# A change to a kernel

A Trainium2 kernel in raw Bass. Each change is traced through the code before it is run; then its result is given, and at the end why.

## The inputs

From the reference program:

~~~python
kernel_name = 'mk_flamingo_gated_d1_seqx_r4_0a0707'
~~~

The reference program's inputs, by name, type and shape:

~~~text
x: float32 [4, 1024, 256]
ctx_768: float32 [4, 154, 192]
mask_BxS2_bk0: bool [4, 154]
g_xattn: float32 [1]
g_ffn: float32 [1]
L0_xattn_W_q: float32 [256, 512]
L0_xattn_W_k: float32 [192, 512]
L0_xattn_W_v: float32 [192, 512]
L0_xattn_W_o: float32 [512, 256]
L0_xattn_b_o: float32 [256]
L0_ffn_gate_w: float32 [32, 256]
L0_ffn_e_bias: float32 [32]
L0_ffn_up_w: float32 [32, 128, 256]
L0_ffn_down_w: float32 [32, 256, 128]
L0_ffn_shared_up_w: float32 [512, 256]
L0_ffn_shared_down_w: float32 [256, 512]
~~~

## The kernel

This version passes the check below. Parts that the changes do not touch are left out, as marked.

~~~python
from contextlib import ExitStack
import concourse.bass as bass
from concourse import mybir
F32 = mybir.dt.float32
BF16 = mybir.dt.bfloat16
I32 = mybir.dt.int32
U32 = mybir.dt.uint32
U8 = mybir.dt.uint8
ALU = mybir.AluOpType
ACT = mybir.ActivationFunctionType
AX_X = mybir.AxisListType.X
P = 128
# ... lines 13 to 16 left out
N_TOK, D = 4096, 256
NB, J = 4, 154
NH, DH, INNER = 8, 64, 512
KC, MC = D // P, INNER // P
NE, NG, GE, TOPG, TOPK = 32, 8, 4, 4, 6
NT = N_TOK // P
TB = 4
NBLK = NT // TB
# ... lines 25 to 29 left out
N_TILES = 224
N_PAIRS = N_TILES // 2
DUMMY = NE * REGION
# ... lines 33 to 51 stand in the diff
    out_tiles = out.rearrange("(t p) d -> t p d", p=P)
    rows = nc.dram_tensor("routed_rows", [DUMMY + NE * P + P, ROW], F32, kind="Internal").ap()
    parts = nc.dram_tensor("token_parts", [TOPK * N_TOK + N_TILES * P, D], F32, kind="Internal").ap()
    part_tiles = parts[0:TOPK * N_TOK, :].rearrange("(t p k) d -> t p (k d)", p=P, k=TOPK)
    with ExitStack() as ctx:
        def sb(name, shape, dt):
            return ctx.enter_context(nc.sbuf_tensor(name, shape, dt))
        def sem(name):
            return ctx.enter_context(nc.semaphore(name))
        ps = ctx.enter_context(nc.psum_tensor("ps", [P, 8, 512], F32))
        x_all = sb("x_all", [P, NT, D], F32)
        big = sb("big", [P, NB * MAP], F32)
        maps_a = [big[:, b * MAP:b * MAP + MAP_A].rearrange("p (c n) -> p c n", c=KC) for b in range(NB)]
        maps_u = [big[:, b * MAP + MAP_A:(b + 1) * MAP].rearrange("p (c n) -> p c n", c=NCH) for b in range(NB)]
        w_exp = big[:, 0:NE * 512].rearrange("p (e n) -> p e n", e=NE)
        w_shared = sb("w_shared", [P, 2048], F32)
        up_sh = w_shared[:, 0:1024].rearrange("p (c s n) -> p c s n", c=KC, s=4)
        down_sh = w_shared[:, 1024:2048].rearrange("p (s n) -> p s n", s=4)
        gate_w = sb("gate_w", [P, KC, NE], F32)
        cst = sb("cst", [P, C_ALL], F32)
        ident = cst[:, C_EYE:C_EYE + P]
# ... lines 73 to 81 left out
        tanh_g = sb("tanh_g", [P, 2], F32)
# ... lines 83 to 90 left out
        mv2 = sb("mv2", [P, TB, 2], F32)
        rstd2 = sb("rstd2", [P, TB], F32)
        x_n1 = sb("x_n1", [P, 2, D], F32)
        x1t = sb("x1t", [P, KC, P], F32)
# ... lines 95 to 114 stand in the diff
        exp_l = sb("exp_l", [P, TB, NE], F32)
# ... lines 116 to 122 left out
        best_f = sb("best_f", [P, TB, 8], F32)
# ... lines 124 to 133 left out
        total = sb("total", [P, TB], F32)
        slot_e = sb("slot_e", [P, TB, NE], F32)
        slot_f = sb("slot_f", [P, TB, TOPK], F32)
        slots = sb("slots", [P, NT, TOPK], U32)
# ... lines 138 to 142 left out
        pair_w = sb("pair_w", [P, 4, 4, 2], F32)
# ... lines 144 to 165 left out
        s_wq = sem("query_output_weights_loaded")
# ... lines 167 to 173 stand in the diff
        s_wqc = sem("query_weights_centred")
# ... lines 175 to 181 left out
        s_x1t = sem("normed_1_t")
        s_sc = sem("scores_psum")
        s_max = sem("max_ready")
        s_exp = sem("exp_ready")
# ... lines 186 to 193 stand in the diff
        s_x2p = sem("normed_2_t_psum")
        s_x2t = sem("normed_2_t")
        s_up = sem("shared_hidden_psum")
        s_relu = sem("shared_relu")
        s_h = sem("shared_hidden")
        s_dn = sem("shared_out_psum")
# ... lines 200 to 205 stand in the diff
        s_rk = sem("rank_psum")
        s_rkr = sem("rank_taken")
# ... lines 208 to 221 left out
        s_ere = sem("expert_relu")
# ... lines 223 to 236 stand in the diff
                if b == 0:
# ... lines 238 to 260 left out
        def _(sp):
            for dst, src in ((wk, w_k), (ctx_s, ctx_t), (wv, w_v)):
                sp.dma_start(dst, src).then_inc(s_wk, 16)
            for dst, src in ((wq, w_q), (wo, w_o)):
                sp.dma_start(dst, src).then_inc(s_wq, 16)
            for i in range(4):
                sp.dma_start(x_all[:, 8 * i:8 * i + 8, :], x_tiles[:, 8 * i:8 * i + 8, :]).then_inc(s_x[i], 16)
            sp.dma_start(w_shared[:], w_sh).then_inc(s_sh, 16)
# ... lines 269 to 278 stand in the diff
                sp.load(regs[q % 4], end_i[0:1, 4 * q:4 * q + 4])
                for j in range(4):
                    at = sp.snap(regs[q % 4][j], min_val=0, max_val=DUMMY)
                    sp.dma_start(rows[bass.ds(at, P), :], pad_row[:]).then_inc(s_zf, 16)
            for i in range(2):
# ... lines 284 to 290 stand in the diff
                if p >= 6:
                    sp.wait_ge(s_xtp, p - 5)
                    sp.wait_ge(s_pick, (p - 6) // 2 + 1)
                for j in range(2):
                    at = sp.snap(regs[p // 2 % 4][p % 2 * 2 + j], min_val=0, max_val=DUMMY + NE * P)
                    sp.dma_start(ring[:, p % 6, j, :], rows[bass.ds(at, P), :]).then_inc(s_ld[p % 6], 16)
            def load_parts(t):
                if t % (NT // NSEG) == 0:
# ... lines 299 to 308 stand in the diff
                    load_parts(PART_LOAD[p])
            sp.wait_ge(s_edn, N_PAIRS)
            for i in range(4):
                sp.wait_ge(s_ys[i], 32 * (N_PAIRS // 4))
            for t in range(N_EARLY, NT):
                sp.dma_start(sums[:, t - N_EARLY, :, :].rearrange("p k d -> p (k d)"),
                             part_tiles[t]).then_inc(s_pl2[t - N_EARLY], 16)
            sp.wait_ge(s_st, 16 * NT)
        @block.gpsimd
        def _(pool):
# ... lines 319 to 337 left out
            def normalise(T):
                pool.wait_ge(s_rs, T + 1)
                p3 = prob[:, T % 2, 0:HJ].rearrange("p (h j) -> p h j", h=NH)
                nc.gpsimd.tensor_tensor(p3, p3, rsum[:, T % 2, :].unsqueeze(2).broadcast_to([P, NH, J]),
                                        ALU.mult).then_inc(s_pn, 1)
            def scatter(t):
                b = t // TB
# ... lines 345 to 351 stand in the diff
                    scatter(T - 10)
# ... lines 353 to 360 stand in the diff
        @block.scalar
        def _(act):
            A = nc.scalar
            act.dma_start(gates[:, 0:1], g_xattn.partition_broadcast(P)).then_inc(s_const, 16)
            act.dma_start(gates[:, 1:2], g_ffn.partition_broadcast(P)).then_inc(s_const, 16)
            act.dma_start(cst[:], consts).then_inc(s_const, 16)
# ... lines 367 to 395 left out
            def exps(T, q):
                act.wait_ge(s_max, 3 * T + q + 1)
                if q == 0 and T >= 2:
                    act.wait_ge(s_ptp, 3 * T - 3)
                for i in range(BANK_H[q]):
                    h = BANK_0[q] + i
                    ins = A.activation(prob[:, T % 2, h * J:(h + 1) * J], ps[:, q, i * J:(i + 1) * J], ACT.Exp,
                                       bias=nmax[:, T % 2, h:h + 1], accum_out=esum[:, T % 2, h:h + 1])
# ... lines 404 to 432 stand in the diff
                if b >= 1:
                    act.wait_ge(s_sel, b)
                A.activation(exp_l[:, :, :].rearrange("p t e -> p (t e)"), ps[:, 5, 0:P], ACT.Exp, scale=-1.0).then_inc(s_le, 1)
            save_x1t(0)
            for T in range(NT + 1):
                if T % 4 == 3 and T >= 7:
                    logits_exp((T - 7) // 4)
                if T + 1 < NT:
# ... lines 441 to 446 stand in the diff
                    save_prob_t(T - 1, 2)
# ... lines 448 to 467 stand in the diff
                    act.wait_ge(s_eup, p - 1)
                A.activation(xt[:, p % 2, :], ps[:, p % 2, :], ACT.Copy).then_inc(s_xts, 1)
            def square(p):
# ... lines 471 to 487 stand in the diff
            save_rows_t(0)
            for p in range(N_PAIRS + 1):
                if p + 1 < N_PAIRS:
                    save_rows_t(p + 1)
                if p < N_PAIRS:
# ... lines 493 to 498 stand in the diff
                if p in PART_LOAD:
                    store(PART_LOAD[p])
# ... lines 501 to 503 left out
        def _(dve):
# ... lines 505 to 566 left out
            def norm_in(T):
                if T >= 2:
                    dve.wait_ge(s_x1p, T - 1)
                V.tensor_scalar(x_n1[:, T % 2, 1:D], x_all[:, T, 1:D], mv1[:, T, 0:1], rstd1[:, T:T + 1],
                                ALU.subtract, ALU.mult).then_inc(s_xn1, 1)
            def maxima(T, q):
                dve.wait_ge(s_sc, 3 * T + q + 1)
                h, n = BANK_0[q], BANK_H[q]
                V.tensor_reduce(nmax[:, T % 2, h:h + n], ps[:, q, 0:n * J].rearrange("p (a j) -> p a j", a=n),
                                op=ALU.max, axis=AX_X, negate=True).then_inc(s_max, 1)
# ... lines 577 to 587 stand in the diff
                dve.drain()
                V.bn_stats(st2[:], x_all[:, T, :])
                dve.drain()
                V.bn_aggr(mv2[:, T % TB, :], st2[:])
# ... lines 592 to 612 stand in the diff
                V.tensor_scalar(score[:], exp_l[:], 1.0, None, ALU.add)
# ... lines 614 to 648 left out
            def router_select(b):
# ... lines 650 to 655 left out
                V.tensor_copy(best_f[:], best_i[:])
                dve.drain()
# ... lines 658 to 669 stand in the diff
                V.tensor_reduce(w, picked[:], op=ALU.add, axis=AX_X)
                dve.drain()
                V.tensor_reduce(total[:], w, op=ALU.add, axis=AX_X)
                dve.drain()
                V.tensor_scalar(total[:], total[:], 1e-20, None, ALU.add)
                dve.drain()
                V.reciprocal(total[:], total[:])
# ... lines 677 to 683 stand in the diff
                V.tensor_tensor(slot_e[:], ps[:, 5, 0:P].rearrange("p (t e) -> p t e", t=TB),
                                base_e.unsqueeze(1).broadcast_to([P, TB, NE]), ALU.add).then_inc(s_rkr, 1)
            def router_slots(b):
# ... lines 687 to 695 left out
                V.tensor_copy(slots[:, TB * b:TB * b + TB, :], slot_f[:]).then_inc(s_slot, 1)
            norm_in(0)
            norm_in(1)
# ... lines 699 to 706 stand in the diff
                    maxima(T, 0)
                if T + 2 < NT:
                    norm_in(T + 2)
# ... lines 710 to 717 stand in the diff
                    router_groups((T - 7) // 4)
                if T % 4 == 0 and T >= 8:
                    router_select((T - 8) // 4)
                if T < NT:
# ... lines 722 to 735 stand in the diff
            dve.wait_ge(s_cnt, 1)
            V.tensor_tensor(end_i[:], ps[0:1, 4, 256:256 + NE], base_e[0:1, :], ALU.add).then_inc(s_end, 1)
# ... lines 738 to 741 left out
            V.tensor_copy(tiles_c, tiles_i)
# ... lines 743 to 750 stand in the diff
            V.tensor_tensor(excl[:], cum[:], tiles_f[:, 0:1], ALU.subtract)
# ... lines 752 to 756 left out
            V.scalar_tensor_tensor(inside, iota_t, cum[:], inside, ALU.is_lt, ALU.mult).then_inc(s_pst, 1)
# ... lines 758 to 760 left out
            V.tensor_copy(exp_b[:], ps[:, 5, 256:256 + N_TILES])
# ... lines 762 to 770 stand in the diff
                    if q >= 4:
                        dve.wait_ge(s_ys[p % 4], 32 * ((p - 8) // 4 + 1))
# ... lines 773 to 782 left out
                V.tensor_tensor(place[:, q % 4, :], pair_w[:, q % 4, :, 1], to_spill[:], ALU.add).then_inc(s_pick, 1)
            def relu(p):
                dve.wait_ge(s_eup, p + 1)
# ... lines 786 to 794 stand in the diff
                V.tensor_tensor(x_all[:, t, :], x_all[:, t, :], g[:, 2, :], ALU.add)
# ... lines 796 to 810 stand in the diff
                V.tensor_tensor(g[:, 0, :], g[:, 0, :], g[:, 1, :], ALU.add)
# ... lines 812 to 815 left out
                V.tensor_tensor(x_all[:, t, :], ps[:, t % 4, 0:D], x_all[:, t, :], ALU.add).then_inc(s_fin, 1)
        @block.tensor
        def _(pe):
            M = nc.tensor.matmul
# ... lines 820 to 854 left out
            def normed_1_t(T):
                pe.wait_ge(s_xn1, T + 1)
# ... lines 857 to 863 stand in the diff
                pe.wait_ge(s_x1t, T + 1)
                if T % (NT // NB) == 0:
                    pe.wait_ge(s_mfix, b + 1)
                for q, nh in enumerate(BANK_H):
                    if T >= 1:
                        pe.wait_ge(s_exp, 3 * T - 2 + q)
                    n = slice(BANK_0[q] * J, (BANK_0[q] + nh) * J)
                    for c in range(KC):
                        ins = M(ps[:, q, 0:nh * J], x1t[:, c, :], maps_a[b][:, c, n], start=c == 0, stop=c == KC - 1,
                                skip_group_check=True)
                    ins.then_inc(s_sc, 1)
            def probs_t(T, g):
# ... lines 876 to 887 stand in the diff
                ins.then_inc(s_ptp, 1)
            def attn_out(T):
                b = T // (NT // NB)
# ... lines 891 to 928 stand in the diff
                M(o, tri_bf[:], sel[:], start=True, stop=False, skip_group_check=True)
                M(o, ones_bf[:], live.unsqueeze(1).broadcast_to([P, TB, NE]), start=False, stop=False, skip_group_check=True)
                for i in range(TB - 1):
# ... lines 932 to 992 stand in the diff
# ... lines 993 to 995 left out
                if T % 4 == 2 and T >= 6:
# ... lines 997 to 1038 stand in the diff
                    for c in range(KC):
# ... lines 1040 to 1044 left out
            def expert_up(p):
                if p % 2 == 0:
# ... lines 1047 to 1053 stand in the diff
                        ins = M(ps[:, 2 + p % 2, j * P:(j + 1) * P], xt[:, p % 2, j * 256 + c * P:j * 256 + (c + 1) * P],
# ... lines 1055 to 1057 left out
            def hidden_t(p):
                pe.wait_ge(s_ere, p + 1)
# ... lines 1060 to 1073 stand in the diff
                            w_exp[:, bass.ds(e, 1), 256:512].rearrange("p a n -> p (a n)"),
                            start=True, stop=True, skip_group_check=True)
                ins.then_inc(s_edn, 1)
            rows_t(0)
            for p in range(N_PAIRS + 1):
# ... lines 1079 to 1082 left out
                if p >= 1:
# ... lines 1084 to 1089 stand in the diff
                    pe.wait_ge(s_fin, t - 3)
# ... lines 1091 to 1095 left out
def kernel(x, ctx_768, mask_BxS2_bk0, g_xattn, g_ffn, L0_xattn_W_q, L0_xattn_W_k, L0_xattn_W_v, L0_xattn_W_o,
# ... lines 1097 to 1109 left out
    up, down = np.asarray(L0_ffn_up_w), np.asarray(L0_ffn_down_w)
# ... lines 1111 to 1148 left out
~~~

## The check

Each version is built for the chip and then run in the instruction-level simulator with its race detector on. The run must end, and the outputs must be finite and agree with the reference within bounds. A version can fail by a data race, a semaphore race, a deadlock, NaN or inf, wrong values, a read of memory that it has not written, or a refusal by the build. The simulator fills memory that was never written with NaN and refuses most reads of bytes that still belong to an earlier tile.

## Change 1, to the kernel above

~~~diff
--- before.py
+++ after.py
@@ -33,19 +33,20 @@
 WIN = P + 2 * J + P
 MAP_A, MAP_U = KC * HJ, NCH * D
 MAP = MAP_A + MAP_U
-EARLY = 19
+EARLY_1 = 19
 AV = [(m, c) for m in range(MC) for c in range(NCH) if c * P < (2 * m + 2) * J and (c + 1) * P > 2 * m * J]
 C_EYE, C_IOTA, C_BASE, C_TRI, C_CUM, C_TILE, C_EXP, C_SEG, C_PAD, C_DST = 0, 128, 160, 192, 320, 448, 672, 673, 674, 675
 C_ALL = C_DST + TB * TOPK
 R_ID, R_W, R_TO, R_BASE, ROW = D, D + TOPK, D + 2 * TOPK, D + 3 * TOPK, D + 3 * TOPK + 2
-NOW = 3
-X2T_BUF = (0, 1, 0, 1, 2, 3, 4, 0)
+EARLY_2 = 29
+GAP = 5
 NSEG = 4
 ROW_0 = DUMMY - TOPK * N_TOK
 DONE = [-(-((TOPK * P * (NT // NSEG) * (g + 1) + NE * (P - 1)) // P) // 2) for g in range(NSEG - 1)]
 PART_LOAD = {50: 0, 53: 1, 56: 2, 59: 3, 62: 4, 65: 5, 68: 6, 71: 7, 74: 8, 77: 9, 80: 10, 83: 11, 86: 12, 89: 13, 92: 14,
              95: 15, 98: 16, 100: 17, 102: 18, 104: 19, 106: 20, 108: 21, 110: 22, 111: 23}
 N_EARLY = len(PART_LOAD)
+SHARED_STEP = {2 + 4 * i: i for i in range(8 * (NBLK - GAP))}
 def flamingo_block(nc, x, ctx_t, mask, g_xattn, g_ffn, w_q, w_k, w_v, w_o, b_o, gate_t, e_bias,
                    w_sh, w_moe, consts, out):
     x_tiles = x.rearrange("(t p) d -> p t d", p=P)
@@ -95,20 +96,26 @@
         x_n2 = sb("x_n2", [P, 8, ROW], F32)
         mid = sb("mid", [P, 12 * ROW + 2 * 1024], F32)
         ring = mid[:, 0:12 * ROW].rearrange("p (r j d) -> p r j d", r=6, j=2)
-        x2t = [mid[:, a:a + 1024].rearrange("p (c n) -> p c n", c=KC)
-               for a in (12 * ROW, 12 * ROW + 1024, 0, 1024, 2048)]
         hid = sb("hid", [P, 2, 4, TB * P], F32)
+        h_late = hid[:, 1, :, :]
+        h_odd = big[:, NE * 512:NE * 512 + 4 * TB * P].rearrange("p (s n) -> p s n", s=4)
+        h_shared = [h_late, h_odd, h_late, h_odd] + [h_late] * 4
+        x_n2b = big[:, NE * 512 + 4 * TB * P:NE * 512 + 4 * TB * P + TB * ROW].rearrange("p (t d) -> p t d", t=TB)
+        hid_0 = hid[:, 0, :, :].rearrange("p s n -> p (s n)")
         att = sb("att", [P, 3 * NCH * P], F32)
         prob = att[:, 0:2 * NCH * P].rearrange("p (r n) -> p r n", r=2)
         prob_t = att[:, 2 * NCH * P:3 * NCH * P]
         xt = att[:, 0:1024].rearrange("p (r n) -> p r n", r=2)
         h_tok = att[:, 1024:1536].rearrange("p (r n) -> p r n", r=2)
         h_t = att[:, 1536:2048].rearrange("p (r n) -> p r n", r=2)
+        x2t = [a.rearrange("p (c n) -> p c n", c=KC) for a in (
+            hid_0[:, 0:1024], hid_0[:, 1024:2048], mid[:, 0:1024], mid[:, 1024:2048], mid[:, 2048:3072],
+            mid[:, 12 * ROW:12 * ROW + 1024], mid[:, 12 * ROW + 1024:12 * ROW + 2048], att[:, 2560:3584])]
         y_sb = hid[:, 0, :, :]
         sums = big[:, 0:8 * TOPK * D].rearrange("p (r k d) -> p r k d", r=8, k=TOPK)
         parts_sb = [a.rearrange("p (k d) -> p k d", k=TOPK) for a in (
             big[:, NE * 512:NE * 512 + TOPK * D], big[:, NE * 512 + TOPK * D:NE * 512 + 2 * TOPK * D],
-            x_n2[:, :, :].rearrange("p t d -> p (t d)")[:, 0:TOPK * D], mid[:, 12 * ROW:12 * ROW + TOPK * D])]
+            x_n2[:, :, :].rearrange("p t d -> p (t d)")[:, 0:TOPK * D])]
         nmax = sb("nmax", [P, 2, NH], F32)
         esum = sb("esum", [P, 2, NH], F32)
         rsum = sb("rsum", [P, 2, NH], F32)
@@ -167,7 +174,7 @@
         s_const = sem("constants_loaded")
         s_mrow = sem("mask_row_loaded")
         s_sh = sem("shared_weights_loaded")
-        s_we = [sem(f"expert_weights_loaded_{i}") for i in range(2)]
+        s_we = [sem(f"expert_weights_loaded_{i}") for i in range(3)]
         s_clr = sem("buffers_cleared")
         s_ready = sem("constants_ready")
         s_tanh = sem("tanh_ready")
@@ -186,8 +193,7 @@
         s_rs = sem("sum_inverted")
         s_pn = sem("prob_ready")
         s_ptp = sem("prob_t_psum")
-        s_pta = sem("prob_t_by_act")
-        s_ptv = sem("prob_t_by_dve")
+        s_pt = sem("prob_t")
         s_av = sem("attn_out_psum")
         s_x1 = sem("residual_ready")
         s_xn2 = sem("normed_2")
@@ -200,6 +206,7 @@
         s_acc = sem("shared_added")
         s_dn2 = sem("late_shared_out_psum")
         s_acc2 = sem("late_shared_added")
+        s_spare = sem("spare_rows_cleared")
         s_lg = sem("logits_psum")
         s_le = sem("logits_exp")
         s_sel = sem("selection_ready")
@@ -223,14 +230,18 @@
         s_ehp = sem("expert_hidden_t_psum")
         s_eht = sem("expert_hidden_t")
         s_edn = sem("expert_out_psum")
-        s_ey = sem("expert_out")
+        s_ey = [sem(f"expert_out_{j}") for j in range(2)]
         s_pick = sem("row_weights_ready")
         s_ys = [sem(f"expert_out_scattered_{i}") for i in range(4)]
-        s_pl = [sem(f"parts_loaded_{i}") for i in range(4)]
+        s_pl = [sem(f"parts_loaded_{i}") for i in range(3)]
         s_pl2 = [sem(f"late_parts_loaded_{i}") for i in range(8)]
         s_pp = sem("parts_psum")
         s_fin = sem("tile_finished")
         s_st = sem("output_stored")
+        def normed(t):
+            return x_n2[:, t % 8, :] if t < NT - TB else x_n2b[:, t % TB, :]
+        def normed_blk(b):
+            return x_n2[:, TB * (b % 2):TB * (b % 2) + TB, :] if b < NBLK - 1 else x_n2b
         block = ctx.enter_context(nc.Block())
         def map_groups():
             for b in range(NB):
@@ -269,10 +280,9 @@
             sp.wait_ge(s_ready, 1)
             sp.dma_start(rows[DUMMY:DUMMY + NE * P, :].rearrange("(t p) d -> p t d", p=P),
                          pad_row[:].unsqueeze(1).broadcast_to([P, NE, ROW])).then_inc(s_zf, 16)
-            sp.wait_ge(s_av, 16)
-            sp.dma_start(w_exp[:, 0:EARLY, :], w_moe[:, 0:EARLY, :]).then_inc(s_we[0], 16)
-            sp.wait_ge(s_av, 32)
-            sp.dma_start(w_exp[:, EARLY:NE, :], w_moe[:, EARLY:NE, :]).then_inc(s_we[1], 16)
+            for i, (a, b, tiles) in enumerate(((0, EARLY_1, 16), (EARLY_1, EARLY_2, 24), (EARLY_2, NE, 32))):
+                sp.wait_ge(s_av, tiles)
+                sp.dma_start(w_exp[:, a:b, :], w_moe[:, a:b, :]).then_inc(s_we[i], 16)
             sp.wait_ge(s_end, 1)
             regs = [[sp.alloc_register(f"sp_row_{i}_{j}") for j in range(4)] for i in range(4)]
             for q in range(NE // 4):
@@ -284,7 +294,7 @@
                 sp.wait_ge(s_sca[i], 16 * 24 * 4)
             sp.wait_ge(s_zf, 16 * (NE + 1))
             sp.wait_ge(s_row, 1)
-            sp.wait_ge(s_up, 28)
+            sp.wait_ge(s_up, 4 * GAP)
             def load_rows(p):
                 if p % 2 == 0:
                     sp.load(regs[p // 2 % 4], row_i[0:1, 2 * p:2 * p + 4])
@@ -299,10 +309,10 @@
                     for i in range(4):
                         sp.wait_ge(s_ys[i], 32 * -(-(DONE[t // (NT // NSEG)] - i) // 4))
                 if t == 0:
-                    sp.wait_ge(s_up, 32)
-                if t >= 4:
-                    sp.wait_ge(s_fin, t - 3)
-                sp.dma_start(parts_sb[t % 4].rearrange("p k d -> p (k d)"), part_tiles[t]).then_inc(s_pl[t % 4], 16)
+                    sp.wait_ge(s_dn, 2 * GAP)
+                if t >= 3:
+                    sp.wait_ge(s_fin, t - 2)
+                sp.dma_start(parts_sb[t % 3].rearrange("p k d -> p (k d)"), part_tiles[t]).then_inc(s_pl[t % 3], 16)
             for p in range(N_PAIRS):
                 load_rows(p)
                 if p in PART_LOAD:
@@ -345,7 +355,7 @@
                 pool.wait_ge(s_slot, b + 1)
                 for k in range(TOPK):
                     nc.gpsimd.indirect_dma_start(
-                        rows, bass.IndirectOffsetOnAxis(ap=slots[:, t, k:k + 1], axis=0), x_n2[:, t % 8, :], None
+                        rows, bass.IndirectOffsetOnAxis(ap=slots[:, t, k:k + 1], axis=0), normed(t), None
                     ).then_inc(s_sca[b % 2], 16)
             for T in range(NT + 10):
                 if T >= 10:
@@ -353,8 +363,8 @@
                 if T < NT:
                     normalise(T)
             for p in range(N_PAIRS):
-                pool.wait_ge(s_ey, p + 1)
                 for j in range(2):
+                    pool.wait_ge(s_ey[j], p + 1)
                     nc.gpsimd.indirect_dma_start(
                         parts, bass.IndirectOffsetOnAxis(ap=place[:, p // 2 % 4, p % 2 * 2 + j:p % 2 * 2 + j + 1], axis=0),
                         y_sb[:, p % 4, j * D:(j + 1) * D], None).then_inc(s_ys[p % 4], 16)
@@ -404,29 +414,36 @@
                 ins.then_inc(s_exp, 1)
             def save_x1t(T):
                 act.wait_ge(s_x1p, T + 1)
-                A.activation(x1t[:, :, :].rearrange("p c n -> p (c n)"), ps[:, 5, 0:256], ACT.Copy).then_inc(s_x1t, 1)
+                A.activation(x1t[:, :, :].rearrange("p c n -> p (c n)"), ps[:, 6, 0:256], ACT.Copy).then_inc(s_x1t, 1)
             def save_prob_t(T, g):
                 act.wait_ge(s_ptp, 3 * T + g + 1)
                 if g == 0 and T >= 1:
                     act.wait_ge(s_av, T)
-                n = 512 if g == 0 else 256
-                A.activation(prob_t[:, 512 * g:512 * g + n], ps[:, 3, 0:n], ACT.Copy).then_inc(s_pta, 1)
-            def hidden(b, s):
-                act.wait_ge(s_up, 4 * b + s + 1)
-                if s == 0 and 2 <= b <= NOW + 1:
-                    act.wait_ge(s_dn, 4 * (b - 1))
-                if s == 0 and b > NOW + 1:
-                    act.wait_ge(s_dn2, 2 * (b - NOW - 1))
-                A.activation(hid[:, b % 2, s, :], ps[:, 6 if b < NOW else s, :], ACT.Relu).then_inc(s_relu, 1)
+                n = 256 if g == 2 else 512
+                A.activation(prob_t[:, 512 * g:512 * g + n], ps[:, 3 + g % 2, 0:n], ACT.Copy).then_inc(s_pt, 1)
+            def hidden(i, s):
+                act.wait_ge(s_up, 4 * i + s + 1)
+                if s == 0 and i >= 2:
+                    act.wait_ge(s_dn, 2 * (i if i == GAP else i - 1))
+                h = h_shared[i][:, s, :]
+                A.activation(h, ps[:, s, :], ACT.Relu).then_inc(s_relu, 1)
                 act.drain()
-                A.activation(hid[:, b % 2, s, :], hid[:, b % 2, s, :], ACT.Square).then_inc(s_h, 1)
+                A.activation(h, h, ACT.Square).then_inc(s_h, 1)
+            def hidden_late(i, s):
+                act.wait_ge(s_up, 4 * i + s + 1)
+                if s == 0 and i == GAP:
+                    act.wait_ge(s_dn, 2 * GAP)
+                if s == 0 and i > GAP:
+                    act.wait_ge(s_dn2, 4 * (i - GAP))
+                h = h_late[:, s, :]
+                A.activation(h, ps[:, 4, :], ACT.Relu).then_inc(s_relu, 1)
+                act.drain()
+                A.activation(h, h, ACT.Square).then_inc(s_h, 1)
             def save_x2t(b, j):
                 act.wait_ge(s_x2p, 2 * b + j + 1)
-                if j == 0 and b in (2, 3, 7):
-                    act.wait_ge(s_up, 12 if b == 7 else 4 * (b - 1))
-                if j == 0 and b >= 2:
-                    act.wait_ge(s_lg, b - 1)
-                A.activation(x2t[X2T_BUF[b]][:, :, 256 * j:256 * j + 256].rearrange("p c (t n) -> p c t n", t=2),
+                if b == NBLK - 1:
+                    act.wait_ge(s_av, NT)
+                A.activation(x2t[b][:, :, 256 * j:256 * j + 256].rearrange("p c (t n) -> p c t n", t=2),
                              ps[:, 5, :].rearrange("p (t c n) -> p c t n", t=2, c=KC), ACT.Copy).then_inc(s_x2t, 1)
             def logits_exp(b):
                 act.wait_ge(s_lg, b + 1)
@@ -441,6 +458,7 @@
                     save_x1t(T + 1)
                 if T >= 1:
                     save_prob_t(T - 1, 0)
+                    save_prob_t(T - 1, 1)
                 if T % 4 == 2 and T >= 6:
                     save_x2t((T - 6) // 4, 0)
                 if T >= 1:
@@ -448,20 +466,20 @@
                 if T % 4 == 2 and T >= 6:
                     save_x2t((T - 6) // 4, 1)
                 if T < NT:
-                    exps(T, 0)
-                if 7 <= T < 7 + 4 * NOW:
-                    hidden((T - 7) // 4, (T - 7) % 4)
-                if T < NT:
-                    exps(T, 1)
-                    exps(T, 2)
+                    for q in range(3):
+                        exps(T, q)
             for s in range(4):
-                hidden(NOW, s)
+                hidden(0, s)
             save_x2t(7, 0)
+            hidden(1, 0)
             save_x2t(7, 1)
+            hidden(1, 1)
             logits_exp(7)
-            for b in range(NOW + 1, NBLK):
+            hidden(1, 2)
+            hidden(1, 3)
+            for i in range(2, GAP):
                 for s in range(4):
-                    hidden(b, s)
+                    hidden(i, s)
             def save_rows_t(p):
                 act.wait_ge(s_xtp, p + 1)
                 if p >= 2:
@@ -471,17 +489,15 @@
                 act.wait_ge(s_ehp, p + 1)
                 if p >= 2:
                     act.wait_ge(s_edn, p - 1)
-                A.activation(h_t[:, p % 2, :], ps[:, 4 + p % 2, 0:256], ACT.Square).then_inc(s_eht, 1)
+                A.activation(h_t[:, p % 2, :], ps[:, 2 + p % 2, 256:512], ACT.Square).then_inc(s_eht, 1)
             def save_out(p):
                 act.wait_ge(s_edn, p + 1)
                 if p % 2 == 0:
                     act.wait_ge(s_pick, p // 2 + 1)
                 if p >= 4:
                     act.wait_ge(s_ys[p % 4], 32 * (p // 4))
-                for j in range(2):
-                    ins = A.activation(y_sb[:, p % 4, j * D:(j + 1) * D], ps[:, 6 + p % 2, j * D:(j + 1) * D], ACT.Copy,
-                                       scale=pair_w[:, p // 2 % 4, p % 2 * 2 + j, 0:1])
-                ins.then_inc(s_ey, 1)
+                A.activation(y_sb[:, p % 4, 0:D], ps[:, 6 + p % 2, 0:D], ACT.Copy,
+                             scale=pair_w[:, p // 2 % 4, p % 2 * 2, 0:1]).then_inc(s_ey[0], 1)
             def store(t):
                 act.wait_ge(s_fin, t + 1)
                 act.dma_start(out_tiles[t], x_all[:, t, :]).then_inc(s_st, 16)
@@ -493,6 +509,8 @@
                     square(p)
                 if p >= 1:
                     save_out(p - 1)
+                if p in SHARED_STEP and SHARED_STEP[p] % 8 < 4:
+                    hidden_late(GAP + SHARED_STEP[p] // 8, SHARED_STEP[p] % 8)
                 if p - 3 in PART_LOAD:
                     store(PART_LOAD[p - 3])
             for p in range(N_PAIRS - 2, N_PAIRS):
@@ -577,11 +595,6 @@
             def invert(T):
                 dve.wait_ge(s_exp, 3 * T + 3)
                 V.reciprocal(rsum[:, T % 2, :], esum[:, T % 2, :]).then_inc(s_rs, 1)
-            def save_prob_t(T):
-                dve.wait_ge(s_ptp, 3 * T + 2)
-                if T >= 1:
-                    dve.wait_ge(s_av, T)
-                V.tensor_copy(prob_t[:, 512:1024], ps[:, 4, :]).then_inc(s_ptv, 1)
             def residual(T):
                 dve.wait_ge(s_av, T + 1)
                 V.tensor_tensor(x_all[:, T, :], ps[:, 7, 0:D], x_all[:, T, :], ALU.add).then_inc(s_x1, 1)
@@ -592,21 +605,21 @@
             def norm_out(b):
                 dve.drain()
                 newton(mv2[:, :, 1], rstd2[:], nwt[:, 0, 0:TB], nwt[:, 1, 0:TB], nwt[:, 2, 0:TB])
-                if b >= 2:
+                if 2 <= b < NBLK - 1:
                     dve.wait_ge(s_x2p, 2 * (b - 1))
                     dve.wait_ge(s_sca[b % 2], 16 * 24 * (b // 2))
                 for i in range(TB):
                     T = TB * b + i
-                    V.tensor_scalar(x_n2[:, T % 8, 0:D], x_all[:, T, :], mv2[:, i, 0:1], rstd2[:, i:i + 1],
+                    V.tensor_scalar(normed(T)[:, 0:D], x_all[:, T, :], mv2[:, i, 0:1], rstd2[:, i:i + 1],
                                     ALU.subtract, ALU.mult).then_inc(s_xn2, 1)
-            def add_shared(t):
-                dve.wait_ge(s_dn, t + 1)
-                V.scalar_tensor_tensor(x_all[:, t, :], ps[:, 6, 0:D], tanh_g[:, 1:2], x_all[:, t, :],
-                                       ALU.mult, ALU.add).then_inc(s_acc, 1)
-            def add_late(b, h):
-                dve.wait_ge(s_dn2, 2 * (b - NOW) + h + 1)
-                x2 = x_all[:, TB * b + 2 * h:TB * b + 2 * h + 2, :].rearrange("p t d -> p (t d)")
-                V.scalar_tensor_tensor(x2, ps[:, 6 + h, :], tanh_g[:, 1:2], x2, ALU.mult, ALU.add).then_inc(s_acc2, 1)
+            def add_shared(i, h):
+                dve.wait_ge(s_dn, 2 * i + h + 1)
+                x2 = x_all[:, TB * i + 2 * h:TB * i + 2 * h + 2, :].rearrange("p t d -> p (t d)")
+                V.scalar_tensor_tensor(x2, ps[:, 6 + h, :], tanh_g[:, 1:2], x2, ALU.mult, ALU.add).then_inc(s_acc, 1)
+            def add_late(t):
+                dve.wait_ge(s_dn2, t - TB * GAP + 1)
+                V.scalar_tensor_tensor(x_all[:, t, :], ps[:, 5, t % 2 * D:(t % 2 + 1) * D], tanh_g[:, 1:2], x_all[:, t, :],
+                                       ALU.mult, ALU.add).then_inc(s_acc2, 1)
             first, other, low, chosen = [grp[:, i, :, :] for i in range(4)]
             def router_groups(b):
                 dve.wait_ge(s_le, b + 1)
@@ -658,12 +671,12 @@
                 V.tensor_tensor(hot[:], iota_e.unsqueeze(1).unsqueeze(1).broadcast_to([P, TB, TOPK, NE]),
                                 best_f[:, :, 0:TOPK].unsqueeze(3).broadcast_to([P, TB, TOPK, NE]), ALU.is_equal)
                 dve.drain()
-                V.tensor_copy(x_n2[:, TB * (b % 2):TB * (b % 2) + TB, R_ID:R_ID + TOPK], best_f[:, :, 0:TOPK])
+                V.tensor_copy(normed_blk(b)[:, :, R_ID:R_ID + TOPK], best_f[:, :, 0:TOPK])
                 V.tensor_reduce(sel[:], hot[:].rearrange("p t k e -> p t e k"), op=ALU.max, axis=AX_X).then_inc(s_sel, 1)
             def router_weights(b):
-                r = slice(TB * (b % 2), TB * (b % 2) + TB)
+                r = normed_blk(b)
                 w = weight[:]
-                V.tensor_scalar(x_n2[:, r, R_TO:R_TO + TOPK], cst[:, C_DST:C_DST + TB * TOPK].rearrange("p (t k) -> p t k", t=TB),
+                V.tensor_scalar(r[:, :, R_TO:R_TO + TOPK], cst[:, C_DST:C_DST + TB * TOPK].rearrange("p (t k) -> p t k", t=TB),
                                 float(TB * b * P * TOPK), None, ALU.add)
                 V.tensor_tensor(picked[:], hot[:], score[:].unsqueeze(2).broadcast_to([P, TB, TOPK, NE]), ALU.mult)
                 dve.drain()
@@ -677,7 +690,7 @@
                 dve.drain()
                 V.tensor_scalar(total[:], total[:], tanh_g[:, 1:2], ROUTED_SCALE, ALU.mult, ALU.mult)
                 dve.drain()
-                V.tensor_tensor(x_n2[:, r, R_W:R_W + TOPK], w, total[:].unsqueeze(2).broadcast_to([P, TB, TOPK]), ALU.mult)
+                V.tensor_tensor(r[:, :, R_W:R_W + TOPK], w, total[:].unsqueeze(2).broadcast_to([P, TB, TOPK]), ALU.mult)
                 dve.drain()
             def rank_taken(b):
                 dve.wait_ge(s_rk, b + 1)
@@ -699,8 +712,6 @@
             for T in range(NT + 1):
                 if T >= 2:
                     residual(T - 2)
-                if 12 <= T < 12 + 4 * NOW:
-                    add_shared(T - 12)
                 if T % 4 == 1 and T >= 9:
                     rank_taken((T - 9) // 4)
                 if T < NT:
@@ -710,8 +721,6 @@
                 if T < NT:
                     maxima(T, 1)
                     maxima(T, 2)
-                if T >= 1:
-                    save_prob_t(T - 1)
                 if T % 4 == 1 and T >= 9:
                     router_slots((T - 9) // 4)
                 if T % 4 == 3 and T >= 7:
@@ -722,14 +731,18 @@
                     invert(T)
                 if T % 4 == 1 and T >= 5:
                     norm_out((T - 5) // 4)
-                if T % 4 == 0 and T >= 8:
+                if T % 4 == 0 and 8 <= T < NT:
                     router_weights((T - 8) // 4)
             residual(NT - 1)
+            V.memset(x_n2b[:, :, R_BASE:ROW], 0.0).then_inc(s_spare, 1)
             rank_taken(6)
             norm_out(7)
+            router_weights(6)
             router_slots(6)
             router_groups(7)
             router_select(7)
+            add_shared(0, 0)
+            add_shared(0, 1)
             router_weights(7)
             rank_taken(7)
             router_slots(7)
@@ -743,8 +756,8 @@
             dve.drain()
             V.tensor_tensor(tiles_f, tiles_c[:, 0:P], tiles_c[:, P:2 * P], ALU.subtract).then_inc(s_til, 1)
             V.tensor_scalar(spill, iota_t, float(P), cst[:, C_PAD:C_PAD + 1], ALU.mult, ALU.add)
-            add_late(3, 0)
-            add_late(3, 1)
+            add_shared(1, 0)
+            add_shared(1, 1)
             dve.wait_ge(s_cum, 1)
             V.tensor_copy(cum[:], ps[:, 4, 384:385])
             dve.drain()
@@ -762,9 +775,9 @@
             V.tensor_tensor(row_i[:], row_0, ps[0:1, 5, 0:N_TILES], ALU.add)
             dve.drain()
             V.tensor_copy(exp_i[:], exp_b[0:1, :]).then_inc(s_row, 1)
-            for b in range(NOW + 1, NBLK):
-                add_late(b, 0)
-                add_late(b, 1)
+            for i in range(2, GAP):
+                add_shared(i, 0)
+                add_shared(i, 1)
             def pick_rows(q):
                 for p in (2 * q, 2 * q + 1):
                     dve.wait_ge(s_ld[p % 6], 32 * (p // 6 + 1))
@@ -786,9 +799,15 @@
                 if p >= 2:
                     dve.wait_ge(s_ehp, p - 1)
                 V.tensor_scalar(h_tok[:, p % 2, :], ps[:, 2 + p % 2, 0:256], 0.0, None, ALU.max).then_inc(s_ere, 1)
+            def save_out(p):
+                dve.wait_ge(s_edn, p + 1)
+                if p >= 4:
+                    dve.wait_ge(s_ys[p % 4], 32 * (p // 4))
+                V.tensor_scalar(y_sb[:, p % 4, D:2 * D], ps[:, 6 + p % 2, D:2 * D], pair_w[:, p // 2 % 4, p % 2 * 2 + 1, 0:1], None,
+                                ALU.mult).then_inc(s_ey[1], 1)
             def add_parts(t):
-                g = parts_sb[t % 4]
-                dve.wait_ge(s_pl[t % 4], 16 * (t // 4 + 1))
+                g = parts_sb[t % 3]
+                dve.wait_ge(s_pl[t % 3], 16 * (t // 3 + 1))
                 V.tensor_tensor(g[:, 0:3, :], g[:, 0:3, :], g[:, 3:6, :], ALU.add)
                 dve.drain()
                 V.tensor_tensor(g[:, 0, :], g[:, 0, :], g[:, 1, :], ALU.add)
@@ -796,15 +815,17 @@
                 dve.drain()
                 V.tensor_tensor(x_all[:, t, :], x_all[:, t, :], g[:, 0, :], ALU.add).then_inc(s_fin, 1)
             pick_rows(0)
-            for p in range(N_PAIRS):
-                relu(p)
+            for p in range(N_PAIRS + 1):
+                if p < N_PAIRS:
+                    relu(p)
+                if p >= 1:
+                    save_out(p - 1)
                 if p % 2 and p + 1 < N_PAIRS:
                     pick_rows((p + 1) // 2)
+                if p in SHARED_STEP and SHARED_STEP[p] % 8 >= 4:
+                    add_late(TB * (GAP + SHARED_STEP[p] // 8) + SHARED_STEP[p] % 4)
                 if p - 1 in PART_LOAD:
                     add_parts(PART_LOAD[p - 1])
-            for p in range(N_PAIRS - 1, N_PAIRS):
-                if p in PART_LOAD:
-                    add_parts(PART_LOAD[p])
             for t in range(N_EARLY, NT):
                 g = sums[:, t - N_EARLY, :, :]
                 dve.wait_ge(s_pl2[t - N_EARLY], 16)
@@ -857,7 +878,7 @@
                 if T >= 1:
                     pe.wait_ge(s_x1t, T)
                 for c in range(KC):
-                    ins = nc.tensor.transpose(ps[:, 5, c * P:(c + 1) * P], x_n1[:, T % 2, c * P:(c + 1) * P], ident)
+                    ins = nc.tensor.transpose(ps[:, 6, c * P:(c + 1) * P], x_n1[:, T % 2, c * P:(c + 1) * P], ident)
                 ins.then_inc(s_x1p, 1)
             def scores(T):
                 b = T // (NT // NB)
@@ -876,12 +897,9 @@
                 if g == 0:
                     pe.wait_ge(s_pn, T + 1)
                     if T >= 1:
-                        pe.wait_ge(s_pta, 2 * T)
-                elif g == 1:
-                    if T >= 1:
-                        pe.wait_ge(s_ptv, T)
-                else:
-                    pe.wait_ge(s_pta, 2 * T + 1)
+                        pe.wait_ge(s_pt, 3 * T)
+                elif g == 2:
+                    pe.wait_ge(s_pt, 3 * T + 1)
                 for c in range(4 * g, min(4 * g + 4, NCH)):
                     ins = nc.tensor.transpose(ps[:, (3, 4, 3)[g], c % 4 * P:(c % 4 + 1) * P],
                                               prob[:, T % 2, c * P:(c + 1) * P], ident)
@@ -891,38 +909,31 @@
                 if T >= 1:
                     pe.wait_ge(s_x1, T)
                 for c in range(NCH):
-                    if c == 0:
-                        pe.wait_ge(s_pta, 2 * T + 1)
-                    if c == 4:
-                        pe.wait_ge(s_ptv, T + 1)
-                    if c == 8:
-                        pe.wait_ge(s_pta, 2 * T + 2)
+                    if c % 4 == 0:
+                        pe.wait_ge(s_pt, 3 * T + c // 4 + 1)
                     ins = M(ps[:, 7, 0:D], prob_t[:, c * P:(c + 1) * P], maps_u[b][:, c, :], start=c == 0, stop=c == NCH - 1)
                 ins.then_inc(s_av, 1)
             def normed_2_t(b, j):
                 pe.wait_ge(s_xn2, TB * b + 2 * j + 2)
                 if j == 1:
                     pe.wait_ge(s_x2t, 2 * b + 1)
-                else:
-                    pe.wait_ge(s_x1t, min(TB * b + 8, NT))
-                    if b >= 1:
-                        pe.wait_ge(s_rkr, b)
+                elif b >= 1:
+                    pe.wait_ge(s_rkr, b)
                 for i in range(2):
                     T = TB * b + 2 * j + i
                     for c in range(KC):
                         ins = nc.tensor.transpose(ps[:, 5, i * 256 + c * P:i * 256 + (c + 1) * P],
-                                                  x_n2[:, T % 8, c * P:(c + 1) * P], ident)
+                                                  normed(T)[:, c * P:(c + 1) * P], ident)
                 ins.then_inc(s_x2p, 1)
             def logits(b):
                 pe.wait_ge(s_x2t, 2 * b + 2)
                 for i in range(TB):
                     for c in range(KC):
-                        ins = M(ps[:, 5, i * NE:(i + 1) * NE], x2t[X2T_BUF[b]][:, c, i * P:(i + 1) * P], gate_w[:, c, :],
+                        ins = M(ps[:, 5, i * NE:(i + 1) * NE], x2t[b][:, c, i * P:(i + 1) * P], gate_w[:, c, :],
                                 start=c == 0, stop=c == KC - 1, skip_group_check=True)
                 ins.then_inc(s_lg, 1)
             def ranks(b):
                 pe.wait_ge(s_sel, b + 1)
-                pe.wait_ge(s_x1t, min(TB * b + 10, NT))
                 if b >= 1:
                     pe.wait_ge(s_slot, b)
                 o = ps[:, 5, 0:P].rearrange("p (t e) -> p t e", t=TB)
@@ -932,61 +943,56 @@
                     ins = M(o[:, i + 1:TB, :], ones_bf[:], sel[:, i:i + 1, :].broadcast_to([P, TB - 1 - i, NE]),
                             start=False, stop=i == TB - 2, skip_group_check=True)
                 ins.then_inc(s_rk, 1)
-            def up(b, s):
-                if s == 0:
-                    pe.wait_ge(s_x2t, 2 * b + 2)
-                if b == 0 and s == 0:
+            def up(i, s):
+                if i == 0 and s == 0:
                     pe.wait_ge(s_sh, 16)
-                if b < NOW:
-                    if 4 * b + s >= 1:
-                        pe.wait_ge(s_relu, 4 * b + s)
-                    if 4 * b + s >= 5:
-                        pe.wait_ge(s_acc, 4 * b + s - 4)
-                elif b > NOW:
-                    pe.wait_ge(s_relu, 4 * b + s - 3)
+                    pe.wait_ge(s_x2t, 2 * GAP)
+                    pe.wait_ge(s_exp, 3 * NT)
+                    pe.wait_ge(s_pt, 3 * NT)
+                if i >= 1:
+                    pe.wait_ge(s_relu, 4 * i + s - 3)
                 for c in range(KC):
-                    ins = M(ps[:, 6 if b < NOW else s, :], up_sh[:, c, s, :], x2t[X2T_BUF[b]][:, c, :], start=c == 0, stop=c == KC - 1)
+                    ins = M(ps[:, s, :], up_sh[:, c, s, :], x2t[i][:, c, :], start=c == 0, stop=c == KC - 1)
                 ins.then_inc(s_up, 1)
-            def down_late(b):
-                pe.wait_ge(s_h, 4 * b + 4)
+            def down(i):
+                pe.wait_ge(s_h, 4 * i + 4)
                 for h in range(2):
-                    if b == NOW:
-                        pe.wait_ge((s_acc, s_x1)[h], (4 * NOW, NT)[h])
+                    if i == 0:
+                        pe.wait_ge((s_x1t, s_x1)[h], NT)
                     else:
-                        pe.wait_ge(s_acc2, 2 * (b - NOW) - 1 + h)
+                        pe.wait_ge(s_acc, 2 * i - 1 + h)
                     for t in (2 * h, 2 * h + 1):
                         for s in range(4):
-                            ins = M(ps[:, 6 + h, t % 2 * D:(t % 2 + 1) * D], hid[:, b % 2, s, t * P:(t + 1) * P], down_sh[:, s, :],
+                            ins = M(ps[:, 6 + h, t % 2 * D:(t % 2 + 1) * D], h_shared[i][:, s, t * P:(t + 1) * P], down_sh[:, s, :],
                                     start=s == 0, stop=s == 3, skip_group_check=True)
-                    ins.then_inc(s_dn2, 1)
-            def down(t):
-                b = t // TB
+                    ins.then_inc(s_dn, 1)
+            def up_late(i, s):
+                if s == 0:
+                    pe.wait_ge(s_x2t, 2 * i + 2)
+                pe.wait_ge(s_relu, 4 * i + s)
+                for c in range(KC):
+                    ins = M(ps[:, 4, :], up_sh[:, c, s, :], x2t[i][:, c, :], start=c == 0, stop=c == KC - 1)
+                ins.then_inc(s_up, 1)
+            def down_late(t):
                 if t % TB == 0:
-                    pe.wait_ge(s_h, 4 * b + 4)
-                pe.wait_ge(s_relu, min(t + 5, 4 * NOW))
-                if t >= 1:
-                    pe.wait_ge(s_acc, t)
+                    pe.wait_ge(s_h, t + TB)
+                if t > TB * GAP:
+                    pe.wait_ge(s_acc2, t - TB * GAP)
                 for s in range(4):
-                    ins = M(ps[:, 6, 0:D], hid[:, b % 2, s, t % TB * P:(t % TB + 1) * P], down_sh[:, s, :],
-                            start=s == 0, stop=s == 3)
-                ins.then_inc(s_dn, 1)
+                    ins = M(ps[:, 5, t % 2 * D:(t % 2 + 1) * D], h_late[:, s, t % TB * P:(t % TB + 1) * P], down_sh[:, s, :],
+                            start=s == 0, stop=s == 3, skip_group_check=True)
+                ins.then_inc(s_dn2, 1)
             normed_1_t(0)
             for T in range(NT + 1):
                 if T < NT:
                     scores(T)
                 if T + 1 < NT:
-                    if T % 4 == 3 and T >= 7:
-                        pe.wait_ge(s_le, (T - 3) // 4)
-                    if T % 4 == 1 and T >= 9:
-                        pe.wait_ge(s_rkr, (T - 5) // 4)
                     normed_1_t(T + 1)
                 if T >= 1:
                     probs_t(T - 1, 0)
                     probs_t(T - 1, 1)
                 if T % 4 == 2 and T >= 6:
                     normed_2_t((T - 6) // 4, 0)
-                if 7 <= T < 7 + 4 * NOW:
-                    up((T - 7) // 4, (T - 7) % 4)
                 if T >= 1:
                     probs_t(T - 1, 2)
                 if T % 4 == 2 and T >= 6:
@@ -997,42 +1003,44 @@
                     logits((T - 6) // 4)
                 if T % 4 == 0 and T >= 8:
                     ranks((T - 8) // 4)
-                if 11 <= T < 11 + 4 * NOW:
-                    down(T - 11)
             for s in range(4):
-                up(3, s)
+                up(0, s)
             normed_2_t(7, 0)
+            up(1, 0)
             normed_2_t(7, 1)
+            up(1, 1)
             logits(7)
+            up(1, 2)
+            up(1, 3)
+            down(0)
             for s in range(4):
-                up(4, s)
+                up(2, s)
             ranks(7)
-            down_late(3)
+            down(1)
             pe.wait_ge(s_slot, NBLK)
             M(ps[:, 4, 0:P], run[:, NE:NE + P], ones_bf[:], start=True, stop=True, skip_group_check=True)
             M(ps[:, 4, P:2 * P], run[:, 0:P], ones_bf[:], start=True, stop=True, skip_group_check=True)
             M(ps[:, 4, 2 * P:2 * P + NE], ones_bf[:], live, start=True, stop=True, skip_group_check=True).then_inc(s_cnt, 1)
             for s in range(4):
-                up(5, s)
+                up(3, s)
             pe.wait_ge(s_til, 1)
             M(ps[:, 4, 384:512], cum_tri, tiles_f, start=True, stop=True, skip_group_check=True).then_inc(s_cum, 1)
-            down_late(4)
+            down(2)
             pe.wait_ge(s_pst, 1)
             M(ps[:, 5, 0:N_TILES], skip_m[:], inside, start=True, stop=True, skip_group_check=True)
             M(ps[:, 5, 256:256 + N_TILES], exp_m[:], inside, start=True, stop=True, skip_group_check=True).then_inc(s_tab, 1)
             for s in range(4):
-                up(6, s)
-            down_late(5)
-            for s in range(4):
-                up(7, s)
-            down_late(6)
-            down_late(7)
+                up(4, s)
+            down(3)
+            down(4)
             pe.wait_ge(s_row, 1)
-            for i in range(2):
+            for i in range(3):
                 pe.wait_ge(s_we[i], 16)
             regs = [[pe.alloc_register(f"pe_exp_{i}_{j}") for j in range(4)] for i in range(2)]
             def rows_t(p):
                 pe.wait_ge(s_ld[p % 6], 32 * (p // 6 + 1))
+                if p == 0:
+                    pe.wait_ge(s_relu, 4 * GAP)
                 if p >= 2:
                     pe.wait_ge(s_xts, p - 1)
                 for j in range(2):
@@ -1047,7 +1055,7 @@
                     pe.load(regs[p // 2 % 2], exp_i[0:1, 2 * p:2 * p + 4])
                 pe.wait_ge(s_xts, p + 1)
                 if p >= 2:
-                    pe.wait_ge(s_ere, p - 1)
+                    pe.wait_ge(s_eht, p - 1)
                 for j in range(2):
                     e = expert(p, j)
                     for c in range(KC):
@@ -1060,14 +1068,15 @@
                 if p >= 2:
                     pe.wait_ge(s_eht, p - 1)
                 for j in range(2):
-                    ins = nc.tensor.transpose(ps[:, 4 + p % 2, j * P:(j + 1) * P], h_tok[:, p % 2, j * P:(j + 1) * P], ident)
+                    ins = nc.tensor.transpose(ps[:, 2 + p % 2, 256 + j * P:256 + (j + 1) * P], h_tok[:, p % 2, j * P:(j + 1) * P], ident)
                 ins.then_inc(s_ehp, 1)
             def expert_down(p):
                 pe.wait_ge(s_eht, p + 1)
                 if p < 2:
-                    pe.wait_ge(s_acc2, 2 * (NBLK - NOW) - 1 + p)
-                if p >= 2:
-                    pe.wait_ge(s_ey, p - 1)
+                    pe.wait_ge(s_acc, 2 * GAP - 1 + p)
+                else:
+                    pe.wait_ge(s_ey[0], p - 1)
+                    pe.wait_ge(s_ey[1], p - 1)
                 for j in range(2):
                     e = expert(p, j)
                     ins = M(ps[:, 6 + p % 2, j * D:(j + 1) * D], h_t[:, p % 2, j * P:(j + 1) * P],
@@ -1084,6 +1093,12 @@
                     expert_down(p - 1)
                 if p < N_PAIRS:
                     hidden_t(p)
+                if p in SHARED_STEP:
+                    i, s = GAP + SHARED_STEP[p] // 8, SHARED_STEP[p] % 8
+                    if s < 4:
+                        up_late(i, s)
+                    else:
+                        down_late(TB * i + s - 4)
             for t in range(N_EARLY, NT):
                 pe.wait_ge(s_pl2[t - N_EARLY], 16)
                 if t >= N_EARLY + 4:
~~~

### Trace

1. Hunks in order.
- Constants: EARLY_1, EARLY_2, GAP=5, and SHARED_STEP with 24 entries at p=2,6,...,94.
- Buffers: h_odd and x_n2b inside `big`; x2t becomes eight buffers (hid_0, mid, att); parts_sb drops to three.
- Semaphores: s_we×3, s_pt, s_spare, s_ey×2, s_pl×3.
- SP: three expert weight loads; waits become s_up 20 and s_dn 10.
- Pool: scatters `normed(t)` and waits on s_ey[j].
- ACT: x1t moves to bank 6; it takes all prob_t copies, hidden and hidden_late; square moves to banks 2/3; save_out keeps half 0.
- DVE: add_shared, add_late, half 1 of save_out, memset of x_n2b.
- PE: banks 0–3 for up, 6/7 for down, 4 for up_late, 5 for down_late; hidden_t writes banks 2/3.

2. Extents. HJ=1232, and NCH=10 fits it. MAP=2464+2560=5024, so `big` is 20096 wide. ROW=276. h_odd is 16384..18432 and x_n2b is 18432..19536, both inside. In att (3840 wide), x2t[7] is 2560..3584, which is prob_t.

3. Do weight loads overwrite live maps? Experts 0..18 end at 9728, inside maps 0 and 1 (10048), after `s_av` 16. Experts 19..28 end at 14848, inside map 2 (15072), after 24. The last chunk ends at 16384 after 32. Each count is the end of the matching eight tiles.

4. Map 3 (15072..20096) holds h_odd and x_n2b. DVE's memset follows `residual(NT - 1)`, which waits s_av 32. ACT's hidden(1,0) follows save_x2t(7,0), which also waits `act.wait_ge(s_av, NT)`. No map read remains. s_spare has no printed waiter, but the scatter of block 7 waits s_slot 8, raised by a later DVE instruction with drains between, so its two spare columns are written.

5. prob_t. s_pt rises three times per tile. For T=0, groups 0 and 1 need no earlier copy, and group 2 needs 1. For T=31, group 0 waits 93, group 2 waits 94, and attn_out waits 94, 95, 96. Bank 4 is reused only after 3T, so its copy is done. ACT's g=0 copy waits s_av T before overwriting prob_t.

6. Bank 5 in the attention loop. normed_2_t(b,0) waits s_rkr b; logits waits s_x2t 2b+2; ranks waits s_sel, which follows s_le. With x1t in bank 6, the dropped s_x1t waits have nothing left to guard.

7. Are the eight x2t buffers safe? x2t[2..4] lie in mid 0..3072 under the ring; SP waits s_up 20, the end of up(4). x2t[5,6] start at 3312, beyond the ring, and no parts buffer remains there. hid_0 is reused by y_sb only after expert work, behind up(0) and up(1) on PE. Earlier users of mid in setup are in lines left out.

8. Could the tail cycle? PE: up(0), normed_2_t(7,0), up(1,0) needing relu 1, normed_2_t(7,1), up(1,1), logits(7), up(1,2..3), down(0). ACT: hidden(0), save_x2t(7,0), hidden(1,0), save_x2t(7,1), hidden(1,1), logits_exp(7), and so on. These match. DVE's add_shared(0,*) needs s_dn 1 and 2, and down(0) precedes ranks(7), whose s_sel 8 precedes add_shared. hidden(2,0) needs s_dn 2, hidden(3,0) 4, hidden(4,0) 6, each issued before the corresponding up. down(3) needs s_acc 5 and 6 after s_row; DVE reaches those after s_tab, which PE issued earlier. No cycle appears.

9. router_weights(6) now follows norm_out(7). score and hot are still block 6's, since router_groups(7) comes later, and router_slots(6) follows it, so the scatter sees finished weights. norm_out(7) writes x_n2b and needs no x_n2 wait.

10. Expert banks 2/3. expert_up(p) now waits `s_eht, p - 1`: for p=2 it needs square(0) finished with bank 2. hidden_t(p) waits s_ere p+1, after relu's read. Thus one engine at a time uses each bank. rows_t(0) waits s_relu 20, freeing banks 0–3.

11. Late shared work. up_late(5,0) waits s_relu 20 and s_x2t 12; up_late(5,3) waits 23. down_late(20) waits s_h 24; down_late(21) waits s_acc2 1; down_late(31) waits 11. hidden_late(6,0) at p=34 waits s_dn2 4, produced by p=30. Bank 4 alternates PE/ACT and bank 5 PE/DVE, each under a wait. All x_all additions end at p=94, before part 20 at p=106.

12. Parts. t=0 loads after s_dn 10, so down(3) has left h_odd; s_sca 16·24·4 has freed x_n2b and x_n2. Load t=3 waits s_fin 1, from DVE p=51. t=23 loads at p=111 after s_fin 21, and DVE's added trip p=112 consumes it. Each s_pl has one load in flight.

13. save_out is now two instructions on two engines. ACT: `act.wait_ge(s_edn, p + 1)`, then reads `ps[:, 6 + p % 2, 0:D]`. DVE: `dve.wait_ge(s_edn, p + 1)`, then reads `ps[:, 6 + p % 2, D:2 * D]`. For p=0 both wait s_edn 1 and read bank 6, columns 0..255 and 256..511, on all 128 partitions. D=256 fp32 is 1 KiB, so both halves share one 2 KiB bank. Does anything order them? s_ey[0] is waited on only by Pool and PE, and so is s_ey[1]. ACT's s_pick 1 is raised long before, in pick_rows(0). Trip p=1 has the same shape on bank 7, and p=111 too. The two reads start from the same event.

14. Is read against read harmless? The Trainium skill's PSUM page says a pairing of ScalarE read with VectorE read on one bank and quadrant raises the collision error even at disjoint columns, and that readers mostly get wrong data. PE's two waits before expert_down(p+2) protect only its own rewrite. Whether the simulator's detector applies this rule to two reads is not shown.

15. Other save_out facts. y_sb[p%4] is rewritten by both halves after s_ys 32·(p//4), both scatters of p-4. Pool waits s_ey[j] per half. pair_w is rewritten by pick_rows(q≥4) only after the s_ys wait for p-8. The DVE operand is a [P,1] scalar in SBUF, which is legal.

16. Weighing. Deadlock, stale data and semaphore counts close in steps 3–12. The remaining fault is the unordered ACT and DVE reads of banks 6/7 in save_out, present on each of 112 pairs. The forecast is a bank conflict there; the chief doubt is whether the detector counts two reads, and if it does not, the version would likely pass.

Verdict before the run: it fails with a data race (chance of passing: 48 in 100).

### Result

The version failed with a data race.

~~~text
PsumBankConflict: PSUM bank conflict (core 0): Activation READ(ps) and the earlier DVE READ(ps) both use PSUM bank 6, partitions 0-31, and nothing orders them: the earlier instruction is DVE instruction #944 and engine Activation is only synchronized with DVE instructions through #943.
Prior Instruction I-7551 : DVE TensorScalarPtr wait:S[expert_out_psum]>=1 out=[dt.float32@hid_set+256:[[4096, 128], [1, 256]]] in=[dt.float32@ps_set+3328:[[4096, 128], [1, 256]], dt.float32@pair_w_set+2:[[32, 128], [1, 1]]] op0=AluOpType.mult reverse0=False op1=AluOpType.bypass reverse1=False apply_transpose=False is_tensor_scalar_addr=False is_scalar_tensor_tensor=False is_tensor_tensor_scan=False negate_second_output=False  update:S[expert_out_1]++1
Current Instruction I-4726 : ACT Activation wait:S[row_weights_ready]>=1 out=[dt.float32@hid_set:[[4096, 128], [1, 256]]] in=[dt.float32@ps_set+3072:[[4096, 128], [1, 256]], 0, dt.float32@pair_w_set:[[32, 128], [1, 1]], 0] func=ActivationFunctionType.Copy  update:S[expert_out_0]++1
~~~

## Trying a fix

Step 13 found this fault. DVE #944 reads bank 6 from column 256 after `expert_out_psum` reaches 1; Activation reads from column 0, ordered only through #943. ACT's `save_out` needs `s_ey[1]` at p + 1: DVE's half already precedes it in program position, behind `relu` rather than `square`.

~~~diff
--- before.py
+++ after.py
@@ -497,4 +497,5 @@
                 if p >= 4:
                     act.wait_ge(s_ys[p % 4], 32 * (p // 4))
+                act.wait_ge(s_ey[1], p + 1)
                 A.activation(y_sb[:, p % 4, 0:D], ps[:, 6 + p % 2, 0:D], ACT.Copy,
                              scale=pair_w[:, p // 2 % 4, p % 2 * 2, 0:1]).then_inc(s_ey[0], 1)
~~~

Each ACT read of bank 6 or 7 now follows DVE's read of the same pair, and PE still waits for both before rewriting. DVE's `save_out(p - 1)` needs `relu(p)`, `s_edn` and older scatters, none behind ACT's `save_out(p - 1)`, so no cycle forms. DVE alone raises `s_ey[1]`, in order, so later increments are safe. The remaining risk is a fault hidden later in the expert loop or in left-out lines. Chance of passing: 85 in 100.

The patched version passed the check.

The run confirms that the added `s_ey[1]` wait in ACT's `save_out` removes the conflict and that the expert loop still ends; the patched version was not run on a chip. The fault is cured: the two reads of one pair now follow each other. The overlap of the two halves within a pair is given up, while the work stays split between ACT and DVE. No other printed place needs the same mending.

## Why change 1 failed

The rule that decides the case comes from the message and from the Trainium skill's PSUM page: two engines on one bank and quadrant conflict, reads against reads and disjoint columns included. That page measures a collision error with mostly wrong data, so a run on a chip would mostly give wrong data when the reads overlap in time. Before the change ACT alone read both halves of a pair, so the two reads came from one engine and the rule did not apply to them.

The trace in hindsight. Step 13 decided it. Step 14 rested the rule on the PSUM page and left open whether the detector counts two reads; the message settles that it does. The recounted numbers hold: 19·512 = 9728, 29·512 = 14848, ring end 12·276 = 3312, `hidden_late(6,0)` at p = 34 waiting for `s_dn2` 4, part 23 added at p = 112. Steps 2 and 7 leaned on left-out lines for NCH and the early users of `mid`. The trace named no second fault, and the run of the patched version showed none.

To carry over. When an evacuation of PSUM is split between ScalarE and VectorE, check that the two parts lie in different banks or quadrants or are ordered by a semaphore; disjoint columns of one bank do not separate them, even for reads.
